# A change to a kernel

A Trainium2 kernel in raw Bass. Each change is traced through the code before it is run; then its result is given, and at the end why.

## The inputs

From the reference program:

~~~python
kernel_name = 'mk_sandwich_d1_jaxref_r4_07a4d1'
_drawn_inputs = setup_inputs
def setup_inputs(seed: int=0):
    np.random.seed(seed)
    _w = jnp.asarray
    def _L0_attn_setup():
        import jax, jax.numpy as jnp
        import numpy as np
        from jax import lax
        BLOCK_LEN = 128
        NEG_INF = -1000000000.0
        key = jax.random.key(seed)
        ks = jax.random.split(key, 8)
        N, L, Dm = (2, 2048, 1024)
        W, H, dh = (256, 16, 64)
        s = lambda fan: 1.0 / np.sqrt(fan)
        return {'inputs': jax.random.normal(ks[0], (N, L, Dm), jnp.float32), 'conv_w': jax.random.normal(ks[1], (3, Dm, 3 * W), jnp.float32) * s(3 * Dm), 'conv_b': jnp.zeros((3 * W,), jnp.float32), 'wq': jax.random.normal(ks[2], (W, H, dh), jnp.float32) * s(W), 'bq': jnp.zeros((H, dh), jnp.float32), 'wk': jax.random.normal(ks[3], (W, H, dh), jnp.float32) * s(W), 'bk': jnp.zeros((H, dh), jnp.float32), 'wv': jax.random.normal(ks[4], (W, H, dh), jnp.float32) * s(W), 'bv': jnp.zeros((H, dh), jnp.float32), 'wo': jax.random.normal(ks[5], (H, dh, W), jnp.float32) * s(H * dh), 'bo': jnp.zeros((W,), jnp.float32), 'proj_w': jax.random.normal(ks[6], (W, Dm), jnp.float32) * s(W), 'proj_b': jnp.zeros((Dm,), jnp.float32)}
    _L0_attn_in = _L0_attn_setup()
    def _L0_ffn_setup():
        import jax, jax.numpy as jnp
        import numpy as np
        LORA_R = 16
        SCALE = 16.0 / np.sqrt(16.0)
        NUM_EXPERTS = 4
        TOP_K = 2
        IN_F = 1024
        OUT_F = 1024
        key = jax.random.key(seed)
        k_x, k_a, k_b, k_r = jax.random.split(key, 4)
        x = jax.random.normal(k_x, (2, 512, IN_F), dtype=jnp.float32)
        A = jax.random.normal(k_a, (NUM_EXPERTS, LORA_R, IN_F), dtype=jnp.float32) * (1.0 / np.sqrt(IN_F))
        B = jax.random.normal(k_b, (NUM_EXPERTS, OUT_F, LORA_R), dtype=jnp.float32) * 0.02
        Wr = jax.random.normal(k_r, (NUM_EXPERTS, IN_F), dtype=jnp.float32) * 0.02
        return {'x': x, 'A': A, 'B': B, 'Wr': Wr}
    _L0_ffn_in = _L0_ffn_setup()
    _d = {'L0_attn_inputs': _L0_attn_in['inputs'], 'L0_attn_conv_w': _L0_attn_in['conv_w'], 'L0_attn_conv_b': _L0_attn_in['conv_b'], 'L0_attn_wq': _L0_attn_in['wq'], 'L0_attn_bq': _L0_attn_in['bq'], 'L0_attn_wk': _L0_attn_in['wk'], 'L0_attn_bk': _L0_attn_in['bk'], 'L0_attn_wv': _L0_attn_in['wv'], 'L0_attn_bv': _L0_attn_in['bv'], 'L0_attn_wo': _L0_attn_in['wo'], 'L0_attn_bo': _L0_attn_in['bo'], 'L0_attn_proj_w': _L0_attn_in['proj_w'], 'L0_attn_proj_b': _L0_attn_in['proj_b'], 'L0_ffn_A': _L0_ffn_in['A'], 'L0_ffn_B': _L0_ffn_in['B'], 'L0_ffn_Wr': _L0_ffn_in['Wr']}
    _x0 = _d['L0_attn_inputs']
    _d['L0_attn_inputs'] = jax.random.normal(jax.random.fold_in(jax.random.key(seed), 1), (4, 512, 1024), dtype=_x0.dtype)
    del _x0
    return _d
def setup_inputs(seed=0):
    import zlib
    import numpy as np
    out = dict(_drawn_inputs(seed))
    spreads = {'L0_attn_conv_b': (0.0, 0.1),
     'L0_attn_bq': (0.0, 0.1),
     'L0_attn_bk': (0.0, 0.1),
     'L0_attn_bv': (0.0, 0.1),
     'L0_attn_bo': (0.0, 0.1),
     'L0_attn_proj_b': (0.0, 0.1)}
    factors = {}
    for name, (base, spread) in spreads.items():
        noise = np.random.default_rng([zlib.crc32(name.encode()), seed]).standard_normal(out[name].shape)
        drawn = base * np.exp(spread * noise) if base else spread * noise
        out[name] = jnp.asarray(drawn.astype(out[name].dtype))
    for name, factor in factors.items():
        out[name] = (out[name] * factor).astype(out[name].dtype)
    return out
~~~

## The kernel

This version passes the check below. Parts that the changes do not touch are left out, as marked.

~~~python
import concourse.bass as bass
from concourse import mybir
from contextlib import ExitStack
F32 = mybir.dt.float32
I32 = mybir.dt.int32
F32R = mybir.dt.float32r
ALU = mybir.AluOpType
ACT = mybir.ActivationFunctionType
AX = mybir.AxisListType
P = 128
NB, L, D = 4, 512, 1024
TB = L // P
KD = D // P
W = 256
KW = W // P
NC = 3 * KW
# ... lines 17 to 21 left out
H, DH = 16, 64
HP = H // 2
E, R = 4, 16
ER = E * R
# ... lines 26 to 29 left out
NEWTON_STEPS = 3
QK_SCALE = 1.0 / DH ** 0.5
NEG_INF = -1e9 / QK_SCALE
CHUNK = 512
# ... lines 34 to 37 left out
RAW_SLOTS, SPLIT_SLOTS = 4, 7
SUM_LEAD = 1
# ... lines 40 to 60 stand in the diff
FILL = {HP: 3, HP + 1: 2, HP + 2: 3}
def slot_order(b, turn):
# ... lines 63 to 67 left out
def side(b):
    plan = {}
# ... lines 70 to 74 left out
def chunk_names():
    names = []
    def conv_names(b, a, z):
        for s in range(a, z):
# ... lines 79 to 85 stand in the diff
        done = 0
        names.extend(("v", b, 0, kt) for kt in range(KW))
        for i in range(HP + LAG):
            if i >= LAG:
                names.append(("wo", b, i - LAG))
            if i == 0:
                names.extend(("v", b, 1, kt) for kt in range(KW))
            if i < HP:
                names.append(("qk", b, i))
# ... lines 95 to 110 stand in the diff
    return comes_again(CHUNKS[k]) and CHUNKS[k][1] > 0
SUMMED = [k for k, name in enumerate(CHUNKS) if is_summed(name)]
WHOLE = [k for k in range(len(CHUNKS)) if is_whole(k)]
LOADED = [k for k, name in enumerate(CHUNKS) if not is_summed(name) and not is_whole(k)]
KEPT = {}
# ... lines 116 to 121 stand in the diff
    if name[:2] != ("conv", 0):
        return False
    _, b, c, j, half = name
    turn = C_ORDER.index(c)
    return turn * SLOTS + slot_order(b, turn).index((j, half)) in LOW_ON_DVE_FIRST
class Plan:
    def __init__(self):
        self.stages, self.known = [], set()
# ... lines 130 to 136 stand in the diff
        self.stages.append(stage)
        self.known.add(stage)
    def at(self, name):
        return [s[1:] for s in self.stages if s[0] == name]
    def later(self, ticks, step):
        self.pending.append((self.clock + ticks, step))
    def tick(self):
# ... lines 144 to 146 left out
        for _, step in due:
# ... lines 148 to 151 left out
    def take(self, use, kind, *freed):
        turns = self.turns[kind]
        n = len(turns)
        turns.append(freed)
        self.bank[use] = kind, n % 2, turns[n - 2] if n >= 2 else None
# ... lines 157 to 176 left out
    def split_chunks(self, upto):
# ... lines 178 to 182 left out
        while self.split <= min(upto, len(CHUNKS) - 1):
            k = self.split
            if k >= SPLIT_SLOTS and ("used", k - SPLIT_SLOTS) not in self.known:
                break
            self.split += 1
# ... lines 188 to 198 stand in the diff
    def std(self, norm, b, t0, n):
        self.put("std", norm, b, t0, n)
    def next_x(self, b, t):
        if b + 2 < NB:
            self.put("load_x", b + 2, t)
    def next_stats(self, b, t):
# ... lines 205 to 221 left out
        for kt in range(KW):
# ... lines 223 to 236 left out
    def attend(self, b, h):
        self.take(("attend", b, h), "stream", "o_low", b, h)
        self.put("attend", b, h)
    def project_wo(self, b, h):
        if h == 0:
# ... lines 242 to 256 stand in the diff
        self.later(1, lambda: self.put("add_norm2", b, t0))
    def norm3(self, b, t0, lag=NORM3_LAG):
        self.put("x1_stats", b, t0)
        self.std("ln3", b, t0, PR)
        self.later(lag, lambda: self.put("scale3", b, t0))
    def lora_turn(self, b, t):
        for half in range(2):
            self.take(("lora_turn", b, t, half), "turn", "x3_t", b, t, half)
        self.put("lora_turn", b, t)
    def lora_mid(self, b, t):
# ... lines 267 to 274 left out
    def lora_out(self, b, t0, kinds=("side", "turn")):
        for t, kind in zip((t0, t0 + 1), kinds):
# ... lines 277 to 285 left out
        plan = side(b - 1)
# ... lines 287 to 297 left out
    def make(self):
        put = self.put
# ... lines 300 to 310 left out
        for kt in range(KD):
# ... lines 312 to 327 left out
        for b in range(NB):
            more = b + 1 < NB
            self.conv_chunks(b, done, ALL)
            done = 0
# ... lines 332 to 340 stand in the diff
                    self.project_wo(b, i - LAG)
                if more and 2 <= i <= HP:
# ... lines 343 to 373 left out
                if i < HP:
                    self.project_qk(b, i, 0)
                    self.project_qk(b, i, 1)
# ... lines 377 to 382 stand in the diff
                    self.conv_chunks(b + 1, done, done + FILL[i])
                    done += FILL[i]
            put("finish_wo", b)
# ... lines 386 to 393 left out
class Signal:
    def __init__(self, sem, events):
        self.sem, self.count, self.raised = sem, {e: i + 1 for i, e in enumerate(events)}, 0
    def __call__(self, *event):
        return self.sem, self.count[event]
    def __contains__(self, event):
        return event in self.count
    def now(self, *event):
        self.raised += 1
        assert self.count[event] == self.raised, event
        return self.sem, 1
# ... lines 405 to 414 left out
        self.engine, self.seen = engine, {}
    def wait_ge(self, sem, value):
        if self.seen.get(sem.name, 0) < value:
            self.engine.wait_ge(sem, value)
            self.seen[sem.name] = value
def build(nc, x, conv_w, wq, wk, wv, wo, proj_w, biases, proj_b, aw, b_t, out):
    with ExitStack() as ctx:
        def sb(name, shape, dt=F32):
            return ctx.enter_context(nc.sbuf_tensor(name, shape, dt))
        def sem(name):
            return ctx.enter_context(nc.semaphore(name))
        ident = sb("ident", [P, P])
        mask = sb("mask", [P, P])
        bias = sb("bias", [P, NC + 3 * HP + KW])
# ... lines 429 to 435 left out
        w_pair = [sb(f"w_pair{i}", [P, 2, CHUNK], F32R) for i in range(SPLIT_SLOTS)]
# ... lines 437 to 456 left out
        work = [sb(f"work{t}", [P, D]) for t in range(TB)]
        y = [v[:, t, :] for t in range(TB)]
        x3_t = prob_t[:, :, :].rearrange("p g (k n) -> p (g k) n", n=P)
# ... lines 460 to 465 left out
        norms = {}
# ... lines 467 to 471 left out
        logits = sb("logits", [P, PR, E])
        above = sb("above", [P, PR, E, E])
        tied = sb("tied", [P, PR, E, E])
        before = sb("before", [P, PR, E, E])
# ... lines 476 to 482 left out
        mid_t = sb("mid_t", [P, PR, P], F32R)
        bank = [ctx.enter_context(nc.psum_tensor(f"bank{i}", [P, 512], F32)) for i in range(8)]
        score_banks, wo_banks = bank[2:4], bank[6:8]
        conv_banks = [bank[2:4], bank[0:2]]
        banks_of = {"stream": bank[0:2], "v": bank[2:4], "turn": bank[4:6], "side": bank[6:8]}
        kept_pairs = nc.dram_tensor("kept_pairs", (len(KEPT), P, 2, CHUNK), F32, kind="Internal").ap()
        plan = Plan()
        stages, at = plan.stages, plan.at
# ... lines 491 to 497 left out
        def raw_of(k):
            if k in SUMMED:
                return sums[SUMMED.index(k) % SUMS]
# ... lines 501 to 508 stand in the diff
        tiles_by_half = lambda name: [(b, t, half) for b, t in at(name) for half in range(2)]
        heads = lambda name: [(b, h, g) for b, h in at(name) for g in range(2)]
        x_turned = Signal(sem("x_turned"), at("turn_x"))
        chunk_used = Signal(sem("chunk_used"), plan.over)
        v_part = Signal(sem("v_part"), [s for s in at("project_v") if s[2] < TB - 1])
        q_part = Signal(sem("q_part"), [(b, h) for b, h, j in at("project_qk") if j == 0])
# ... lines 515 to 521 stand in the diff
        delta = Signal(sem("delta"), [(b, t, j) for b, t in pairs("lora_out") for j in range(2)])
        x_scaled_act = Signal(sem("x_scaled_act"), [s for s in at("scale_x") if s[1] < TB // 2])
        xt_full = Signal(sem("xt_full"), at("copy_x"))
        f_high = Signal(sem("f_high"), at("x_hi"))
        split_high = Signal(sem("split_high"), at("split"))
# ... lines 527 to 529 left out
        q_out = Signal(sem("q_out"), [(b, h) for b, h, j in at("project_qk") if j == 0])
# ... lines 531 to 542 stand in the diff
                "x_stats": lambda b, t: [("ln1", b, t)],
                "proj_bias": lambda b, t, n: [("ln2", b, t, n)],
# ... lines 545 to 551 stand in the diff
        f_low = Signal(sem("f_low"), at("x_lo"))
        filters = [CHUNKS[k][2:] + (k,) for (k,) in at("sum")]
# ... lines 554 to 557 left out
        split_low_dve = Signal(sem("split_low_dve"), [(k,) for (k,) in at("split") if low_on_dve(k)])
# ... lines 559 to 561 left out
        k_out = Signal(sem("k_out"), [(b, h) for b, h, j in at("project_qk") if j == 1])
# ... lines 563 to 565 left out
        prob_t_full = Signal(sem("prob_t_full"), heads("turn_prob"))
# ... lines 567 to 578 stand in the diff
        pad_done = Signal(sem("pad_done"), [(i, col) for i in range(2) for col in (0, L + 1)])
        before_steps = Signal(sem("before_steps"), [(i,) for i in range(E)])
        filt_pool = Signal(sem("filt_pool"), at("filter_x"))
# ... lines 582 to 589 stand in the diff
        s_tap1 = [sem(f"s_tap1_{h}") for h in range(HALVES)]
        s_small, s_lora = sem("s_small"), sem("s_lora")
        s_whole = [sem(f"s_whole{i}") for i in range(SPLIT_SLOTS)]
        s_kept = [sem(f"s_kept{i}") for i in range(SPLIT_SLOTS)]
        raw_full, work_full, stored, tap1_full = Arrival(), Arrival(), Arrival(), Arrival()
        whole_full, pair_kept = Arrival(), Arrival()
        for stage, *a in stages:
# ... lines 597 to 610 left out
            elif stage == "store":
                for t in (a[1], a[1] + 1):
                    stored.expect(s_out[t], a[0], t)
# ... lines 614 to 631 stand in the diff
            def take(use):
                kind, i, freed = plan.bank[use]
                if freed:
                    w.wait_ge(*bank_free(*freed))
                return banks_of[kind][i]
            def drained(use):
                for freed in plan.drain[use]:
                    w.wait_ge(*bank_free(*freed))
            def use_chunk(*name):
                k = NUMBER[name]
                if is_whole(k):
                    w.wait_ge(*whole_full(k))
                else:
                    w.wait_ge(*split_high(k))
                    w.wait_ge(*split_low(k))
                return k, w_hi[k % SPLIT_SLOTS], w_lo[k % SPLIT_SLOTS]
# ... lines 648 to 728 left out
            def attend(b, h):
                acc = take(("attend", b, h))
                for g in range(2):
                    head = (2 * h + g) * DH
                    w.wait_ge(*prob_t_full(b, h, g))
                    for t in range(TB):
                        w.wait_ge(*v_out(b, head // 512, t))
                        toks = slice(t * P, (t + 1) * P)
                        ins = pe.matmul(acc[g * DH:(g + 1) * DH, toks], v[:, t, head:head + DH], prob_t[:, g, toks], start=True, stop=True)
                    ins.then_inc(*attended.now(b, h, g))
            def project_wo(b, h):
                if h == 0:
                    drained(("project_wo", b))
                k, wh, wl = use_chunk("wo", b, h)
                w.wait_ge(*o_low_done(b, h))
                for m in range(KW):
# ... lines 745 to 760 stand in the diff
                for half in range(2):
                    dst = take(("lora_turn", b, t, half))
                    for i in range(4):
                        kt = half * 4 + i
                        ins = pe.transpose(dst[:, i * P:(i + 1) * P], y[t][:, kt * P:(kt + 1) * P], ident[:, :])
                    ins.then_inc(*x3_turned.now(b, t, half))
            def lora_mid(b, t):
                acc = take(("lora_mid", b, t))
                for kt in range(KD):
                    w.wait_ge(*x3_t_full(b, t, kt // 4))
                    ins = pe.matmul(acc[:, 0:ER + E], x3_t[:, kt, :], aw_sb[:, kt, :], start=kt == 0, stop=kt == KD - 1)
# ... lines 772 to 795 left out
        def scalar_program(act):
            w = Waits(act)
            def scale_row(norm, b, t0, t, dst, src):
                _, rr, nmr = norms[norm]
                w.wait_ge(*std_done(norm, b, t0))
                return act.activation(dst, src, ACT.Identity, bias=nmr[:, t:t + 1], scale=rr[:, t:t + 1])
# ... lines 802 to 831 left out
            def conv_out_(b, turn):
# ... lines 833 to 842 left out
                else:
                    act.activation(m12[:, 0, :], inner_bank[:, 0:L2], ACT.Copy)
                    ins = act.activation(m12[:, 1, :], m2_bank[:, L2:L], ACT.Copy)
                ins.then_inc(*m12_out.now(b, turn))
# ... lines 847 to 854 left out
            def project_v(b, n, t):
# ... lines 856 to 862 stand in the diff
                    kind, i, _ = plan.bank["project_qk", b, h, j]
# ... lines 864 to 866 left out
                    act.activation(q_t[:, :], banks_of[kind][i][:, :], ACT.Identity, bias=head_bias(0, h)).then_inc(*q_out.now(b, h))
            def exp(b, h, g, part):
                w.wait_ge(*ntop_done(b, h, g))
                for t in range(part * TB // 2, (part + 1) * TB // 2):
                    ins = act.activation(prob[:, g, t, :], prob[:, g, t, :], ACT.Exp, bias=ntop[:, g, t:t + 1], scale=QK_SCALE,
                                         accum_out=total[:, g, t:t + 1])
                if part:
                    ins.then_inc(*exp_done.now(b, h, g))
            def attend(b, h):
                kind, i, _ = plan.bank["attend", b, h]
# ... lines 877 to 879 left out
                act.activation(o_hi[:, :], banks_of[kind][i][:, :], ACT.Identity, bias=head_bias(2, h)).then_inc(*o_high.now(b, h))
            def finish_wo(b):
# ... lines 882 to 890 stand in the diff
            def lora_turn(b, t):
                for half in range(2):
                    kind, i, _ = plan.bank["lora_turn", b, t, half]
                    w.wait_ge(*x3_turned(b, t, half))
                    if t:
                        w.wait_ge(*mid_done(b, t - 1))
                    act.activation(x3_t[:, half * 4:(half + 1) * 4, :], banks_of[kind][i][:, :].rearrange("p (k n) -> p k n", n=P),
                                   ACT.Copy).then_inc(*x3_t_full.now(b, t, half))
            def gates(b, t0):
                w.wait_ge(*shifted(b, t0))
                act.activation(gexp[:, :, :], gexp[:, :, :], ACT.Exp).then_inc(*gexp_done.now(b, t0))
            def turn_mid(b, t0):
                kind, i, _ = plan.bank["turn_mid", b, t0]
                w.wait_ge(*mid_turned(b, t0))
# ... lines 905 to 918 stand in the diff
                if stage in run:
                    run[stage](*args)
        def vector_program(dve):
            w = Waits(dve)
            def std(norm, b, t0, n):
                mv, rr, nmr = norms[norm]
                ts = slice(t0, t0 + n)
                r, h, u = rr[:, ts], varh[:, ts], newton[:, ts]
                step = [0]
                def link(ins):
                    event = (norm, b, t0, n, step[0])
                    ins.then_inc(*std_steps.now(*event))
                    w.wait_ge(*std_steps(*event))
                    step[0] += 1
                for t in range(t0, t0 + n):
                    if norm in ("ln1", "ln3"):
                        w.wait_ge(*stats_done(norm, b, t))
                    else:
                        w.wait_ge(*stats_done(norm, b, t, 1))
                for t in range(t0, t0 + n):
                    ins = dve.bn_aggr(mv[:, t, :], stats[:, t, :, :])
                link(ins)
                link(dve.tensor_scalar(h, mv[:, ts, 1], EPS, 0.5, ALU.add, ALU.mult))
                link(dve.tensor_scalar(r.bitcast(I32), h.bitcast(I32), -0.5, GUESS, ALU.mult, ALU.add))
                for _ in range(NEWTON_STEPS):
# ... lines 944 to 951 stand in the diff
            def x_stats(b, t):
                w.wait_ge(*work_full("x", b, t))
                both_halves(t, work[t]).then_inc(*stats_done.now("ln1", b, t))
            def scale_x(b, t):
                if t >= TB // 2:
                    _, rr, nmr = norms["ln1"]
                    w.wait_ge(*std_done("ln1", b, 0))
                    dve.tensor_scalar(work[t][:, :], work[t][:, :], rr[:, t:t + 1], nmr[:, t:t + 1],
                                      ALU.mult, ALU.add).then_inc(*x_scaled_dve.now(b, t))
# ... lines 961 to 1066 left out
            def finish_wo(b):
                for m in range(KW):
                    w.wait_ge(*po_high(b, m))
                    dve.scalar_tensor_tensor(out=po_lo[:, m, :], in0=wo_banks[m][:, :], scalar=out_bias(m), in1=po_hi[:, m, :].bitcast(F32),
                                             op0=ALU.add, op1=ALU.subtract).then_inc(*po_low_done.now(b, m))
            def proj_bias(b, t, n):
                kind, i, _ = plan.bank["project_out", b, t, n]
                half = y[t][:, n * 512:(n + 1) * 512]
                w.wait_ge(*proj_done(b, t, n))
                w.wait_ge(*attended(b, HP - 1, 1))
                dve.tensor_tensor(half, banks_of[kind][i][:, :], projb[:, n * 512:(n + 1) * 512], ALU.add).then_inc(*attn_out.now(b, t, n))
# ... lines 1078 to 1088 stand in the diff
                    both_halves(t, work[t]).then_inc(*stats_done.now("ln3", b, t))
            def mid_out(b, t):
                kind, n, _ = plan.bank["lora_mid", b, t]
                acc, i = banks_of[kind][n], t % PR
                w.wait_ge(*mid_done(b, t))
                if (b, t) >= (0, PR):
                    at_b, at_pair = back(TB // PR, b, t // PR, 1)
                    w.wait_ge(*mid2_full(at_b, at_pair * PR))
                dve.tensor_copy(mid[:, i, :], acc[:, 0:ER])
                dve.tensor_copy(logits[:, i, :], acc[:, ER:ER + E]).then_inc(*logits_out.now(b, t))
            def gates(b, t0):
# ... lines 1100 to 1104 left out
                def link(ins):
                    event = (b, t0, step[0])
                    ins.then_inc(*gate_steps.now(*event))
                    w.wait_ge(*gate_steps(*event))
                    step[0] += 1
# ... lines 1110 to 1131 left out
            def lora_out(b, t0):
                for t in (t0, t0 + 1):
                    for j in range(2):
                        kind, i, _ = plan.bank["lora_out", b, t, j]
# ... lines 1136 to 1145 stand in the diff
                "project_qk": project_qk, "scores": scores, "normalise": normalise, "turn_prob": turn_prob, "attend": attend,
                "finish_wo": finish_wo, "proj_bias": proj_bias, "add_norm2": add_norm2, "x1_stats": x1_stats, "mid_out": mid_out,
                "gates": gates, "lora_out": lora_out, "out_scale": out_scale,
# ... lines 1149 to 1152 left out
        def gpsimd_program(pool):
# ... lines 1154 to 1181 left out
            def split(k):
                if not low_on_dve(k):
                    n = width_of(k)
                    hi, lo = w_hi[k % SPLIT_SLOTS][:, 0:n], w_lo[k % SPLIT_SLOTS][:, 0:n]
                    w.wait_ge(*split_high(k))
# ... lines 1187 to 1193 left out
            def normalise(b, h, g):
                w.wait_ge(*rtotal_done(b, h, g))
# ... lines 1196 to 1215 stand in the diff
                    run[stage](*args)
        def sync_program(sp):
            w = Waits(sp)
# ... lines 1219 to 1223 left out
            def bring(k):
                i, n, first = k % SPLIT_SLOTS, width_of(k), KEPT[weights_of(CHUNKS[k])]
                w.wait_ge(*chunk_used(k - SPLIT_SLOTS))
                if k - SPLIT_SLOTS in KEPT.values():
# ... lines 1228 to 1238 stand in the diff
                slot, full = raw_slots[n % RAW_SLOTS], s_raw[n % RAW_SLOTS]
                if n >= RAW_SLOTS:
                    earlier = LOADED[n - RAW_SLOTS]
                    w.wait_ge(*split_high(earlier))
                    w.wait_ge(*split_low(earlier))
                    if CHUNKS[earlier][:2] == ("conv", 0):
                        _, _, c, j, half = CHUNKS[earlier]
                        w.wait_ge(*(outer_full if j else outer_kept)(c, half))
                by_tile = slot[:, :].rearrange("p (k n) -> p k n", k=HALF)
                if name[0] == "conv":
                    _, b, c, j, half = name
                    if j == 0:
                        sp.dma_start(by_tile, tap_half(0, c, half)).then_inc(full, 16)
                    else:
                        sp.dma_start(by_tile, tap_half(2, c, half)).then_inc(full, 16)
                elif name[0] == "v":
# ... lines 1255 to 1261 stand in the diff
                else:
                    for j, weights in enumerate((wq, wk)):
                        sp.dma_start(by_tile[:, j * KW:(j + 1) * KW, :], columns_of(weights, name[2] * P, P)).then_inc(full, 16)
            def load_tap1(c):
# ... lines 1266 to 1270 left out
            def load_x(b, t):
                if b >= 2:
                    w.wait_ge(*stored(b - 2, t))
                elif b:
                    w.wait_ge(*x_turned(0, KD - 1))
                sp.dma_start(work[t][:, :], x[b * TB + t]).then_inc(s_work[t], 16)
# ... lines 1277 to 1282 stand in the diff
                sp.dma_start(projb[:, :], proj_b).then_inc(s_small, 16)
                sp.dma_start(aw_sb[:, :, :], aw.rearrange("(k p) n -> p k n", p=P)).then_inc(s_small, 16)
# ... lines 1285 to 1297 stand in the diff
                    run[stage](*args)
            for t in range(TB):
                w.wait_ge(*stored(NB - 1, t))
# ... lines 1301 to 1332 left out
~~~

## The check

Each version is built for the chip and then run in the instruction-level simulator with its race detector on. The run must end, and the outputs must be finite and agree with the reference within bounds. A version can fail by a data race, a semaphore race, a deadlock, NaN or inf, wrong values, a read of memory that it has not written, or a refusal by the build. The simulator fills memory that was never written with NaN and refuses most reads of bytes that still belong to an earlier tile.

## Change 1, to the kernel above

~~~diff
--- before.py
+++ after.py
@@ -40,21 +40,19 @@
 PR = 2
 SUMS = 3
 LOW_ON_DVE_FIRST = {1, 2, 5, 8, 11, 12, 15, 19, 20, 21, 23, 25, 29, 35, 36, 37, 40, 42, 46, 47}
-LEAD = 5
+LEAD, KEEP_LEAD = 5, 2
 NORM3_LAG, OUT_LAG, STORE_LAG = 1, 4, 1
 LAG = 3
 SIDE = [
-    (9, "project_out", 0, 0), (9, "project_out", 0, 1), (10, "project_out", 2, 0), (11, "add_norm2", 0), (11, "project_out", 2, 1),
-    (16, "add_norm2", 2), (16, "norm3", 0), (20, "lora_turn", 0), (23, "norm3", 2), (23, "lora_mid", 0),
-    (23, "lora_turn", 1), (25, "lora_mid", 1), (26, "lora_turn", 2), (28, "gates", 0), (28, "lora_mid", 2),
-    (29, "lora_turn", 3), (30, "turn_mid", 0), (31, "lora_mid", 3), (33, "lora_out", 0), (35, "gates", 2),
-    (37, "turn_mid", 2), (38, "lora_out", 2), (38, "next_x", 0), (38, "next_x", 1), (43, "next_x", 2),
-    (44, "next_stats", 0), (44, "next_stats", 1), (44, "next_x", 3), (46, "next_stats", 2),
+    (9, "project_out"), (10, "add_norm2", 0), (12, "add_norm2", 2), (14, "norm3", 0), (18, "norm3", 2),
+    (24, "lora_turn", 0), (25, "lora_mid", 0), (26, "lora_turn", 1), (27, "lora_mid", 1), (29, "gates", 0),
+    (30, "lora_turn", 2), (31, "lora_mid", 2), (32, "lora_turn", 3), (33, "lora_mid", 3), (35, "turn_mid", 0),
+    (35, "gates", 2), (36, "lora_out", 0), (41, "turn_mid", 2), (42, "lora_out", 2),
+    (44, "next_x", 0), (44, "next_x", 1), (47, "next_x", 2), (47, "next_x", 3), (47, "next_stats", 0), (47, "next_stats", 1),
 ]
 TAIL = [
-    ("project_out", 0, 0), ("project_out", 0, 1), ("add_norm2", 0), ("project_out", 2, 0, "stream", 0), ("tick",),
-    ("norm3", 0, 3), ("project_out", 2, 1, "turn", 2), ("tick",), ("tick",), ("tick",), ("lora_turn", 0), ("lora_mid", 0),
-    ("add_norm2", 2), ("tick",), ("lora_turn", 1), ("norm3", 2, 2), ("tick",), ("lora_mid", 1), ("tick",), ("gates", 0),
+    ("project_out", ("side", "side", "stream", "stream")), ("add_norm2", 0), ("tick",), ("norm3", 0, 1), ("add_norm2", 2), ("tick",),
+    ("norm3", 2, 1), ("lora_turn", 0), ("lora_mid", 0), ("tick",), ("lora_turn", 1), ("lora_mid", 1), ("tick",), ("gates", 0),
     ("lora_turn", 2), ("lora_mid", 2), ("lora_turn", 3), ("lora_mid", 3), ("tick",), ("turn_mid", 0), ("gates", 2),
     ("lora_out", 0, ("side", "v")), ("turn_mid", 2), ("lora_out", 2, ("stream", "turn")),
 ]
@@ -79,7 +77,7 @@
             names.append(("conv", b, C_ORDER[s // SLOTS], *slot_order(b, s // SLOTS)[s % SLOTS]))
             for stage, args in side(b - 1).get(s, []):
                 if stage == "project_out":
-                    names.extend(("proj",) + args + (kt,) for kt in range(KW))
+                    names.extend(("proj", b - 1, n, kt) for n in range(2) for kt in range(KW))
     done = 0
     for b in range(NB):
         conv_names(b, done, ALL)
@@ -95,16 +93,14 @@
             if b + 1 < NB and i in FILL:
                 conv_names(b + 1, done, done + FILL[i])
                 done += FILL[i]
-    for stage, *args in TAIL:
-        if stage == "project_out":
-            names.extend(("proj", NB - 1, *args[:2], kt) for kt in range(KW))
+    names.extend(("proj", NB - 1, n, kt) for n in range(2) for kt in range(KW))
     return names
 CHUNKS = chunk_names()
 NUMBER = {name: k for k, name in enumerate(CHUNKS)}
 def is_summed(name):
     return name[0] == "conv" and name[1] == 0 and name[3] in (1, 2)
 def weights_of(name):
-    return name[:1] + (name[3:] if name[0] == "proj" else name[2:])
+    return name[:1] + name[2:]
 def comes_again(name):
     return name[0] != "conv" or name[3] in (1, 2)
 def is_whole(k):
@@ -116,6 +112,7 @@
 for k, name in enumerate(CHUNKS):
     if comes_again(name):
         KEPT.setdefault(weights_of(name), k)
+KEEP = list(KEPT.values())
 KEPT_AT = {weights: i for i, weights in enumerate(KEPT)}
 def low_on_dve(k):
     name = CHUNKS[k]
@@ -130,7 +127,7 @@
         self.clock, self.pending = 0, []
         self.turns = {"stream": [], "v": [], "turn": [], "side": []}
         self.bank, self.drain = {}, {}
-        self.loaded = self.brought = self.split = self.added = 0
+        self.kept = self.loaded = self.brought = self.split = self.added = 0
         self.over = []
         self.make()
     def put(self, *stage):
@@ -188,11 +185,12 @@
             if not is_whole(k):
                 self.put("split", k)
             self.load_chunks()
-            if k in KEPT.values():
-                self.put("keep", k)
     def use_chunk(self, *name, over=True):
         k = NUMBER[name]
         self.split_chunks(k + LEAD)
+        while self.kept < len(KEEP) and KEEP[self.kept] <= k + KEEP_LEAD:
+            self.put("keep", KEEP[self.kept])
+            self.kept += 1
         if over:
             self.over.append((k,))
             self.known.add(("used", k))
@@ -242,15 +240,13 @@
             self.drained(("project_wo", b), "side")
         self.use_chunk("wo", b, h)
         self.put("project_wo", b, h)
-    def project_out(self, b, t0, n, kind="side", lag=0):
-        for t in (t0, t0 + 1):
-            self.take(("project_out", b, t, n), kind, "attn_out", b, t, n)
-            for kt in range(KW):
-                self.use_chunk("proj", b, t0, n, kt, over=t > t0)
-            self.put("project_out", b, t0, t, n)
-            if lag:
-                self.later(lag, lambda t=t: self.put("proj_bias", b, t, n))
-            else:
+    def project_out(self, b, kinds=("side",) * TB):
+        for t, kind in enumerate(kinds):
+            for n in range(2):
+                self.take(("project_out", b, t, n), kind, "attn_out", b, t, n)
+                for kt in range(KW):
+                    self.use_chunk("proj", b, n, kt, over=t == TB - 1)
+                self.put("project_out", b, t, n)
                 self.put("proj_bias", b, t, n)
     def add_norm2(self, b, t0):
         self.std("ln2", b, t0, PR)
@@ -332,9 +328,6 @@
             for t in range(TB):
                 self.tick()
                 self.project_v(b, 0, t)
-                if more and t == 3:
-                    put("x_stats", b + 1, TB - 1)
-                    self.std("ln1", b + 1, 0, TB)
             self.settle()
             for i in range(HP + LAG):
                 if i >= LAG:
@@ -377,6 +370,9 @@
                     if more and i:
                         put("filter_x", b + 1, i)
                 if i == 0 and more:
+                    for t in (TB - 2, TB - 1):
+                        put("x_stats", b + 1, t)
+                    self.std("ln1", b + 1, 0, TB)
                     for t in range(TB):
                         put("scale_x", b + 1, t)
                 if more and i in FILL:
@@ -501,8 +497,6 @@
             return raw_slots[LOADED.index(k) % RAW_SLOTS]
         def width_of(k):
             return KW * P if CHUNKS[k][0] == "wo" else CHUNK
-        def adds_on_dve(b, t):
-            return b == NB - 1 and t % 2 == 1
         def back(size, b, i, by):
             return divmod(b * size + i - by, size)
         pairs = lambda name: [(b, t) for b, t0 in at(name) for t in (t0, t0 + 1)]
@@ -515,7 +509,7 @@
         scored = Signal(sem("scored"), heads("scores"))
         prob_turned = Signal(sem("prob_turned"), heads("turn_prob"))
         attended = Signal(sem("attended"), heads("attend"))
-        proj_part = Signal(sem("proj_part"), [(b, t, n) for b, t0, t, n in at("project_out") if t == t0])
+        proj_part = Signal(sem("proj_part"), [s for s in at("project_out") if s[1] < TB - 1])
         x3_turned = Signal(sem("x3_turned"), tiles_by_half("lora_turn"))
         mid_done = Signal(sem("mid_done"), at("lora_mid"))
         mid_turned = Signal(sem("mid_turned"), at("turn_mid"))
@@ -531,12 +525,11 @@
         exp_done = Signal(sem("exp_done"), [s[:3] for s in at("exp") if s[3] == 1])
         o_high = Signal(sem("o_high"), at("attend"))
         po_high = Signal(sem("po_high"), [(b, m) for (b,) in at("finish_wo") for m in range(KW)])
-        ln2_done = Signal(sem("ln2_done"), pairs("add_norm2"))
         ln3_done = Signal(sem("ln3_done"), pairs("scale3"))
         x3_t_full = Signal(sem("x3_t_full"), tiles_by_half("lora_turn"))
         gexp_done = Signal(sem("gexp_done"), at("gates"))
         mid_t_full = Signal(sem("mid_t_full"), at("turn_mid"))
-        ln4_done = Signal(sem("ln4_done"), [(b, t, j) for b, t in pairs("out_scale") for j in range(2)])
+        moe_done = Signal(sem("moe_done"), pairs("out_scale"))
         lora_high = Signal(sem("lora_high"), [(i,) for i in range(2)])
         stats_done = Signal(sem("stats_done"), [
             e for s in stages for e in {
@@ -545,7 +538,7 @@
                 "x1_stats": lambda b, t0: [("ln3", b, t) for t in (t0, t0 + 1)],
                 "lora_out": lambda b, t0: [("ln4", b, t, j) for t in (t0, t0 + 1) for j in range(2)],
             }.get(s[0], lambda *a: [])(*s[1:])])
-        std_steps = Signal(sem("std_steps"), [s + (i,) for s in at("std") for i in range(3 + 3 * NEWTON_STEPS)])
+        std_steps = Signal(sem("std_steps"), [s + (i,) for s in at("std") for i in range(3 + 3 * NEWTON_STEPS + (s[0] == "ln4"))])
         std_done = Signal(sem("std_done"), [s[:3] for s in at("std")])
         x_scaled_dve = Signal(sem("x_scaled_dve"), [s for s in at("scale_x") if s[1] >= TB // 2])
         filt_dve = Signal(sem("filt_dve"), at("filter_x"))
@@ -567,12 +560,12 @@
         o_low_done = Signal(sem("o_low_done"), at("attend"))
         po_low_done = Signal(sem("po_low_done"), [(b, m) for (b,) in at("finish_wo") for m in range(KW)])
         attn_out = Signal(sem("attn_out"), at("proj_bias"))
-        x1_dve = Signal(sem("x1_dve"), [s for s in pairs("add_norm2") if adds_on_dve(*s)])
+        x1_done = Signal(sem("x1_done"), pairs("add_norm2"))
         logits_out = Signal(sem("logits_out"), at("mid_out"))
         gate_steps = Signal(sem("gate_steps"), [s + (i,) for s in at("gates") for i in range(11)])
         shifted = Signal(sem("shifted"), at("gates"))
         mid2_full = Signal(sem("mid2_full"), at("gates"))
-        moe_dve = Signal(sem("moe_dve"), [s for s in pairs("out_scale") if adds_on_dve(*s)])
+        ln4_added = Signal(sem("ln4_added"), [(b, t, j) for b, t in pairs("out_scale") for j in range(2)])
         lora_low = Signal(sem("lora_low"), [(i,) for i in range(2)])
         ident_steps = Signal(sem("ident_steps"), [("zero",), ("full",)])
         mask_steps = Signal(sem("mask_steps"), [("zero",), ("full",)])
@@ -582,8 +575,6 @@
         split_low_pool = Signal(sem("split_low_pool"), [(k,) for (k,) in at("split") if not low_on_dve(k)])
         m12_summed = Signal(sem("m12_summed"), [s + (i,) for s in at("conv_out") for i in range(2)])
         prob_full = Signal(sem("prob_full"), at("normalise"))
-        x1_pool = Signal(sem("x1_pool"), [s for s in pairs("add_norm2") if not adds_on_dve(*s)])
-        moe_pool = Signal(sem("moe_pool"), [s for s in pairs("out_scale") if not adds_on_dve(*s)])
         s_raw = [sem(f"s_raw{i}") for i in range(RAW_SLOTS)]
         s_work = [sem(f"s_work{t}") for t in range(TB)]
         s_out = [sem(f"s_out{t}") for t in range(TB)]
@@ -614,18 +605,16 @@
         x_scaled = lambda b, t: x_scaled_act(b, t) if t < TB // 2 else x_scaled_dve(b, t)
         split_low = lambda k: split_low_dve(k) if low_on_dve(k) else split_low_pool(k)
         raw_ready = lambda k: sum_full(k) if k in SUMMED else raw_full(k)
-        x1_done = lambda b, t: x1_dve(b, t) if adds_on_dve(b, t) else x1_pool(b, t)
-        moe_done = lambda b, t: moe_dve(b, t) if adds_on_dve(b, t) else moe_pool(b, t)
         conv_done = lambda b, turn: chunk_used(NUMBER["conv", b, C_ORDER[turn], J_ORDER[-1], HALVES - 1])
         v_full = lambda b, n, t: v_part(b, n, t) if t < TB - 1 else chunk_used(NUMBER["v", b, n, KW - 1])
         qk_done = lambda b, h, j: chunk_used(NUMBER["qk", b, h]) if j else q_part(b, h)
         wo_done = lambda b, h: chunk_used(NUMBER["wo", b, h])
-        proj_done = lambda b, t, n: chunk_used(NUMBER["proj", b, t - 1, n, KW - 1]) if t % PR else proj_part(b, t, n)
+        proj_done = lambda b, t, n: proj_part(b, t, n) if t < TB - 1 else chunk_used(NUMBER["proj", b, n, KW - 1])
         c_turn = lambda c: C_ORDER.index(c)
         def bank_free(kind, *event):
             return {
                 "xt": xt_full, "v_out": v_out, "q_out": q_out, "k_out": k_out, "prob_t": prob_t_full, "o_low": o_low_done,
-                "attn_out": attn_out, "x3_t": x3_t_full, "logits": logits_out, "mid_t": mid_t_full, "ln4": ln4_done,
+                "attn_out": attn_out, "x3_t": x3_t_full, "logits": logits_out, "mid_t": mid_t_full, "ln4": ln4_added,
             }[kind](*event)
         def tensor_program(pe):
             w = Waits(pe)
@@ -745,16 +734,16 @@
                     cols = slice(m * P, (m + 1) * P)
                     ins = mm3(wo_banks[m][:, :], wh[:, cols], wl[:, cols], o_hi[:, :], o_lo[:, :], h == 0, h == HP - 1)
                 ins.then_inc(*chunk_used.now(k))
-            def project_out(b, t0, t, n):
+            def project_out(b, t, n):
                 acc = take(("project_out", b, t, n))
                 toks = slice(t * P, (t + 1) * P)
                 for kt in range(KW):
-                    k, wh, wl = use_chunk("proj", b, t0, n, kt)
+                    k, wh, wl = use_chunk("proj", b, n, kt)
                     w.wait_ge(*po_low_done(b, kt))
                     ins = mm3(acc[:, :], po_hi[:, kt, toks], po_lo[:, kt, toks], wh[:, :], wl[:, :], kt == 0, kt == KW - 1)
-                    if t > t0:
+                    if t == TB - 1:
                         ins.then_inc(*chunk_used.now(k))
-                if t == t0:
+                if t < TB - 1:
                     ins.then_inc(*proj_part.now(b, t, n))
             def lora_turn(b, t):
                 w.wait_ge(*ln3_done(b, t))
@@ -856,7 +845,7 @@
                 kind, i, _ = plan.bank["project_v", b, n, t]
                 w.wait_ge(*v_full(b, n, t))
                 if b:
-                    w.wait_ge(*moe_done(b - 1, t))
+                    w.wait_ge(*x3_turned(b - 1, t, 1))
                 act.activation(v[:, t, n * 512:(n + 1) * 512], banks_of[kind][i][:, :], ACT.Copy).then_inc(*v_out.now(b, n, t))
             def project_qk(b, h, j):
                 if j == 0:
@@ -882,9 +871,6 @@
                 for m in range(KW):
                     w.wait_ge(*wo_done(b, HP - 1))
                     act.activation(po_hi[:, m, :], wo_banks[m][:, :], ACT.Identity, bias=out_bias(m)).then_inc(*po_high.now(b, m))
-            def add_norm2(b, t0):
-                for t in (t0, t0 + 1):
-                    scale_row("ln2", b, t0, t, y[t], y[t]).then_inc(*ln2_done.now(b, t))
             def scale3(b, t0):
                 for t in (t0, t0 + 1):
                     scale_row("ln3", b, t0, t, y[t], work[t][:, :]).then_inc(*ln3_done.now(b, t))
@@ -905,14 +891,23 @@
                 act.activation(mid_t[:, :, :], banks_of[kind][i][:, 0:PR * P].rearrange("p (t n) -> p t n", n=P),
                                ACT.Copy).then_inc(*mid_t_full.now(b, t0))
             def out_scale(b, t0):
+                _, _, nmr = norms["ln4"]
                 for t in (t0, t0 + 1):
-                    for j in range(2):
-                        kind, i, _ = plan.bank["lora_out", b, t, j]
-                        scale_row("ln4", b, t0, t, y[t][:, j * 512:(j + 1) * 512], banks_of[kind][i][:, :]).then_inc(*ln4_done.now(b, t, j))
+                    w.wait_ge(*ln4_added(b, t, 1))
+                    act.activation(work[t][:, :], work[t][:, :], ACT.Identity, bias=nmr[:, t:t + 1]).then_inc(*moe_done.now(b, t))
+            def store(b, t0):
+                for t in (t0, t0 + 1):
+                    w.wait_ge(*moe_done(b, t))
+                    act.dma_start(out[b * TB + t], work[t][:, :]).then_inc(s_out[t], 16)
+            def keep(k):
+                i, n = k % SPLIT_SLOTS, width_of(k)
+                w.wait_ge(*split_high(k))
+                w.wait_ge(*split_low(k))
+                act.dma_start(kept_pairs[KEPT_AT[weights_of(CHUNKS[k])], :, :, 0:n], w_pair[i][:, :, 0:n].bitcast(F32)).then_inc(s_kept[i], 16)
             run = {
                 "scale_x": scale_x, "small_on_act": small_on_act, "copy_x": copy_x, "x_hi": x_hi, "split": split,
                 "lora_weights": lora_weights, "conv_out": conv_out_, "conv_split": conv_split, "project_v": project_v,
-                "project_qk": project_qk, "exp": exp, "attend": attend, "finish_wo": finish_wo, "add_norm2": add_norm2,
+                "project_qk": project_qk, "exp": exp, "attend": attend, "finish_wo": finish_wo, "keep": keep, "store": store,
                 "scale3": scale3, "lora_turn": lora_turn, "gates": gates, "turn_mid": turn_mid, "out_scale": out_scale,
             }
             for stage, *args in stages:
@@ -944,8 +939,11 @@
                     link(dve.tensor_tensor(u, r, r, ALU.mult))
                     link(dve.tensor_tensor(u, u, h, ALU.mult))
                     link(dve.scalar_tensor_tensor(out=r, in0=u, scalar=1.5, in1=r, op0=ALU.subtract, op1=ALU.mult))
-                dve.scalar_tensor_tensor(out=nmr[:, ts], in0=mv[:, ts, 0], scalar=-1.0, in1=r,
-                                         op0=ALU.mult, op1=ALU.mult).then_inc(*std_done.now(norm, b, t0))
+                ins = dve.scalar_tensor_tensor(out=nmr[:, ts], in0=mv[:, ts, 0], scalar=-1.0, in1=r, op0=ALU.mult, op1=ALU.mult)
+                if norm == "ln4":
+                    link(ins)
+                    ins = dve.tensor_tensor(nmr[:, ts], nmr[:, ts], norms["ln2"][2][:, ts], ALU.add)
+                ins.then_inc(*std_done.now(norm, b, t0))
             def both_halves(t, src):
                 dve.bn_stats(stats[:, t, 0, :], src[:, 0:512])
                 return dve.bn_stats(stats[:, t, 1, :], src[:, 512:1024])
@@ -1078,11 +1076,12 @@
                 w.wait_ge(*attn_out(b, t, n))
                 dve.bn_stats(stats[:, t, n, :], half).then_inc(*stats_done.now("ln2", b, t, n))
             def add_norm2(b, t0):
+                _, rr, _ = norms["ln2"]
+                w.wait_ge(*std_done("ln2", b, t0))
                 for t in (t0, t0 + 1):
-                    if adds_on_dve(b, t):
-                        w.wait_ge(*work_full("residual", b, t))
-                        w.wait_ge(*ln2_done(b, t))
-                        dve.tensor_tensor(work[t][:, :], work[t][:, :], y[t], ALU.add).then_inc(*x1_dve.now(b, t))
+                    w.wait_ge(*work_full("residual", b, t))
+                    dve.scalar_tensor_tensor(out=work[t][:, :], in0=y[t], scalar=rr[:, t:t + 1], in1=work[t][:, :],
+                                             op0=ALU.mult, op1=ALU.add).then_inc(*x1_done.now(b, t))
             def x1_stats(b, t0):
                 for t in (t0, t0 + 1):
                     w.wait_ge(*x1_done(b, t))
@@ -1136,10 +1135,14 @@
                         w.wait_ge(*delta(b, t, j))
                         dve.bn_stats(stats[:, t, j, :], banks_of[kind][i][:, :]).then_inc(*stats_done.now("ln4", b, t, j))
             def out_scale(b, t0):
+                _, rr, _ = norms["ln4"]
+                w.wait_ge(*std_done("ln4", b, t0))
                 for t in (t0, t0 + 1):
-                    if adds_on_dve(b, t):
-                        w.wait_ge(*ln4_done(b, t, 1))
-                        dve.tensor_tensor(work[t][:, :], work[t][:, :], y[t], ALU.add).then_inc(*moe_dve.now(b, t))
+                    for j in range(2):
+                        kind, i, _ = plan.bank["lora_out", b, t, j]
+                        half = work[t][:, j * 512:(j + 1) * 512]
+                        dve.scalar_tensor_tensor(out=half, in0=banks_of[kind][i][:, :], scalar=rr[:, t:t + 1], in1=half,
+                                                 op0=ALU.mult, op1=ALU.add).then_inc(*ln4_added.now(b, t, j))
             run = {
                 "std": std, "x_stats": x_stats, "scale_x": scale_x, "filter_x": filter_x, "x_lo": x_lo, "sum": sum_, "split": split,
                 "lora_weights": lora_weights, "set_up": set_up, "conv_add": conv_add, "conv_split": conv_split,
@@ -1196,20 +1199,8 @@
                 pool.tensor_tensor(prob[:, g, :, :], prob[:, g, :, :],
                                    rtotal[:, g, :].rearrange("p (t o) -> p t o", o=1).broadcast_to([P, TB, P]),
                                    ALU.mult).then_inc(*prob_full.now(b, h, g))
-            def add_norm2(b, t0):
-                for t in (t0, t0 + 1):
-                    if not adds_on_dve(b, t):
-                        w.wait_ge(*work_full("residual", b, t))
-                        w.wait_ge(*ln2_done(b, t))
-                        pool.tensor_tensor(work[t][:, :], work[t][:, :], y[t], ALU.add).then_inc(*x1_pool.now(b, t))
-            def out_scale(b, t0):
-                for t in (t0, t0 + 1):
-                    if not adds_on_dve(b, t):
-                        w.wait_ge(*ln4_done(b, t, 1))
-                        pool.tensor_tensor(work[t][:, :], work[t][:, :], y[t], ALU.add).then_inc(*moe_pool.now(b, t))
             run = {
                 "constants": constants, "filter_x": filter_x, "split": split, "conv_out": conv_out_, "normalise": normalise,
-                "add_norm2": add_norm2, "out_scale": out_scale,
             }
             for stage, *args in stages:
                 if stage in run:
@@ -1228,11 +1219,6 @@
                     w.wait_ge(*pair_kept(k - SPLIT_SLOTS))
                 w.wait_ge(*pair_kept(first))
                 sp.dma_start(w_pair[i][:, :, 0:n].bitcast(F32), kept_pairs[KEPT_AT[weights_of(CHUNKS[k])], :, :, 0:n]).then_inc(s_whole[i], 16)
-            def keep(k):
-                i, n = k % SPLIT_SLOTS, width_of(k)
-                w.wait_ge(*split_high(k))
-                w.wait_ge(*split_low(k))
-                sp.dma_start(kept_pairs[KEPT_AT[weights_of(CHUNKS[k])], :, :, 0:n], w_pair[i][:, :, 0:n].bitcast(F32)).then_inc(s_kept[i], 16)
             def load(k):
                 name = CHUNKS[k]
                 n = LOADED.index(k)
@@ -1255,7 +1241,7 @@
                     _, b, half, kt = name
                     sp.dma_start(slot[:, :], wv[kt * P:(kt + 1) * P, half * 512:(half + 1) * 512]).then_inc(full, 16)
                 elif name[0] == "proj":
-                    _, b, t0, half, kt = name
+                    _, b, half, kt = name
                     sp.dma_start(slot[:, :], proj_w[kt * P:(kt + 1) * P, half * 512:(half + 1) * 512]).then_inc(full, 16)
                 elif name[0] == "wo":
                     sp.dma_start(slot[:, 0:KW * P], wo[name[2] * P:(name[2] + 1) * P, :]).then_inc(full, 16)
@@ -1277,6 +1263,8 @@
             def load_residual(b, t):
                 if b + 1 < NB:
                     w.wait_ge(*x_turned(b + 1, KD - 1))
+                else:
+                    w.wait_ge(*stored(b - 1, t))
                 sp.dma_start(work[t][:, :], x[b * TB + t]).then_inc(s_work[t], 16)
             def setup():
                 sp.dma_start(bias[:, :], biases).then_inc(s_small, 16)
@@ -1285,13 +1273,9 @@
                 for rows in (slice(0, ER), slice(ER, 2 * ER)):
                     for i, half in enumerate(lora_raw):
                         sp.dma_start(half[rows, :], b_t[:, i * 512:(i + 1) * 512]).then_inc(s_lora, 16)
-            def store(b, t0):
-                for t in (t0, t0 + 1):
-                    w.wait_ge(*moe_done(b, t))
-                    sp.dma_start(out[b * TB + t], work[t][:, :]).then_inc(s_out[t], 16)
             run = {
-                "load": load, "bring": bring, "keep": keep, "load_tap1": load_tap1, "load_x": load_x, "load_residual": load_residual,
-                "setup": setup, "store": store,
+                "load": load, "bring": bring, "load_tap1": load_tap1, "load_x": load_x, "load_residual": load_residual,
+                "setup": setup,
             }
             for stage, *args in stages:
                 if stage in run:
~~~

### Trace

1. Hunks in order.
- `KEEP_LEAD`, new `SIDE`/`TAIL`: tick positions; `project_out` becomes one call for all tiles.
- `chunk_names`, `weights_of`: proj names lose `t0`.
- `KEEP`, `self.kept`, `use_chunk`: `keep` is put by use, not by split.
- `Plan.project_out`: loops t, n, kt; banks "side", or "stream" in the tail.
- `make`: `x_stats` for tiles 2 and 3 and `std("ln1")` move to `i == 0`.
- Signals: `x1_done`, `moe_done`, `ln4_added` replace the split adds; `std_steps` gains one for ln4.
- PE `project_out`; ACT `project_v` waits `x3_turned`; ACT loses `add_norm2`, gains `store` and `keep`; `out_scale` is split between DVE and ACT.
- DVE: `add_norm2` and `out_scale` fused with `scalar_tensor_tensor`; Pool loses both.
- SP: `keep` and `store` leave; `load_residual` gains a `stored` wait.

2. Algebra. DVE `add_norm2` writes work = y·rr2 + residual, so nmr2 is missing from x1. Does ln3 then go wrong? The missing term is one constant per token, and ln3 subtracts the token mean, so its output is unchanged. At the end, DVE adds lora·rr4, and ACT adds `nmr[:, t:t + 1]` of ln4, which `std` turned into nmr4 + nmr2. The sum is the old result. `norms["ln2"][2]` for block b is rewritten only by `std("ln2", b+1, ...)`, put after block b's ln4 on the same DVE stream.

3. `std` steps. Links: aggr 0, h 1, guess 2, Newton 3 to 11, which is 12 = 3 + 9. For ln4 the nmr write is link 12, so 13 events; `(s[0] == "ln4")` adds exactly that, since `at("std")` gives (norm, b, t0, n). The added `tensor_tensor` reads nmr4 after its link wait. It reads nmr2 after DVE's own `w.wait_ge(*std_done("ln2", b, t0))` in `add_norm2`. Both same-engine reads are therefore covered by semaphores, one of the cures that the Trainium skill's Vector engine page names for a read after write.

4. DVE `add_norm2` operands: y[t] and work[t] are SBUF starting at partition 0, rr is [P,1]. y was waited through `attn_out` in `proj_bias`, work through `work_full("residual", b, t)`, rr through `std_done`. Then `x1_stats` waits `x1_done`. ACT `scale3` overwrites y after `std_done("ln3")`, which follows `x1_stats`, so DVE's read of y is finished.

5. DVE `out_scale`: one PSUM input, one SBUF input, output equal to in1: legal. The bank was ready through `delta` before the stats. Work halves were read by ACT `scale3`; the chain `ln3_done`, PE turn, mid, `delta` orders that before the write. ACT waits `ln4_added(b, t, 1)`, and half 0 came earlier on DVE. The bank's release kind "ln4" now maps to `ln4_added`, raised by its last reader. Does ACT's read of nmr4 collide with next block's `std("ln4")`? ACT's `moe_done` precedes `store`, `stored(b, t)` precedes load_x(b+2) and so `x_turned(b+2)`, which precedes residual(b+1), which DVE waits on before its x1. For the last block, `stored(2, t)` is waited explicitly. Ordered.

6. v and y share bytes. `project_v(b)` formerly waited `moe_done(b-1, t)` because out_scale wrote y. No such write remains; the last reader is PE's half-1 transpose, and `x3_turned(b - 1, t, 1)` fires after it. Half 0 precedes on PE, whose matmuls complete in program order by the Trainium skill's TensorE page.

7. proj chunks. With base k, t=0 uses base..base+3. Only t=3 marks them over, in the order n0k0, n0k1, n1k0, n1k1, matching names and PE's `chunk_used.now(k)`. During t=0..2 the split loop stops at base+7, whose slot needs used(base); everything needed now is at most base+3. No stall. `proj_part` has t=0..2 and PE raises it once per (t, n); t=3 uses `chunk_used` of kt=1.

8. Side banks at project_out: can PE start bank 7 while `finish_wo` reads it? `project_out` makes eight side takes per middle block and four in the tail, as before, so parity is unchanged. The first acc waits `po_low_done(b, 0)`, and kt=1 waits `po_low_done(b, 1)` before the second acc. The tail's stream takes for `project_out` rise from two to four and its turn takes fall by two, keeping both parities; each take waits its freed event.

9. `keep` on ACT. At use of k, splits run toward k+5, then keeps up to k+2 are put, so split(k) precedes keep(k) on ACT. Slot reuse, split or bring of k+7, needs used(k), which is after keep(k) was put. Hence no self-wait on ACT even if the unprinted ACT split waits `pair_kept`. KEEP is ascending by construction. `bring` waits `pair_kept(first)`. The pair's halves are ready by `split_high` and `split_low`.

10. `store` on ACT waits its own `moe_done`, then raises s_out. SP's `load_x` waits `stored(b-2, t)`. Ticks: lora_out 2 at 42, scale at 46, store at 47, next_x at 47: the same gap of five as 38 to 43 before. For the last residual, store and load are now on different queues; `w.wait_ge(*stored(b - 1, t))` orders work[t]. DMA completion, not queue order, is what that wait uses, as the skill's DMA page demands.

11. Stage order in the tail: project_out, std ln2, tick puts add_norm2 0, then x1_stats 0; the next tick puts scale3 0 and add_norm2 2; x1_stats 2, lora_turn 0 follow; the third tick puts scale3 2 before lora_turn 2. Side: add_norm2 at 11 and 13, x1_stats 14 and 18, scale3 15 and 19, turns from 24. gates 0 at 29 precedes lora_mid 2 at 31, so `mid2_full` is met. turn_mid 0 stands before gates 2 at 35. lora_out 0 at 36 scales at 40, before turn_mid 2 at 41.

12. `x_stats`: tiles 0 and 1 from `next_stats`, 2 and 3 at `i == 0`, then std and scale_x in order. Previously 0 to 2 and then 3: four either way. How tiles of block 1 are reached while b is 0 is in unprinted `side`/`next_stats` lines; nothing printed shows a duplicate.

13. Dispatch tables: DVE still lists `add_norm2` and `out_scale`, ACT lists `keep`, `store`, `out_scale`; every removed signal's printed users are gone.

14. Weighing: no printed line yields a fault. The riskiest access is ACT's `keep` DMA reading a pair slot about to be reused; placement before used(k) and `pair_kept` in `bring` close the printed part. Residual doubt lies in unprinted split waits and block 1's statistics. The forecast is a pass.

Verdict before the run: it passes the check (chance of passing: 82 in 100).

### Result

The version passed the check. It also gave the right result on a Trainium2 chip.

## Why change 1 passed

A near version failed with a data race:

~~~text
RaceCondition: Single-core race (core 0)
WRITE(work0) without proper synchronization with prior op READ(work0) that updates s_out0 to 48, but this WRITE only waited on s_out0 >= 32. Both are SDMA packets (numbered per (queue, engine) ring, over the whole run, in the order their producers registered them): prior is packets on HWDGE queue of Activation (qActDynamicHW) engines 0,1,2,3,4,5,6,7,8,9,10,11,12,13,14,15 (#56 on engine 0); current is packets on HWDGE queue of SP (qSPDynamicHW) engines 0,1,2,3,4,5,6,7,8,9,10,11,12,13,14,15 (#319 on engine 0): different DMA queues, and nothing but a waited semaphore orders packets across queues. [cut]
[cut]
~~~

From that version to this one:

~~~diff
--- before.py
+++ after.py
@@ -1264,4 +1264,6 @@
                 if b + 1 < NB:
                     w.wait_ge(*x_turned(b + 1, KD - 1))
+                else:
+                    w.wait_ge(*stored(b - 1, t))
                 sp.dma_start(work[t][:, :], x[b * TB + t]).then_inc(s_work[t], 16)
             def setup():
~~~

The easiest place to break was `work[t]` in the last block, because this change moves `store` from the SP queue to `act.dma_start(out[b * TB + t], work[t][:, :])` on the Activation queue. The next write of those bytes, `load_residual`, stays on SP.

For b below 3, `w.wait_ge(*x_turned(b + 1, KD - 1))` reaches back through the load of block b + 1, which for b of 1 or 2 waited `stored(b - 1, t)`. For b = 3 no such load exists. SP's last wait on this count came from `load_x(3, t)`, which waits `stored(1, t)`, that is 32.

The added `w.wait_ge(*stored(b - 1, t))` asks for block 2's store, 16 × 3 = 48. The near version lacks only that branch. Its message shows the gap: the prior READ(work0) brings s_out0 to 48, the SP write waited only for 32, and the two are on different queues.

The rule is in the message: nothing but a waited semaphore orders packets across queues. The Trainium skill's DMA page also asks for a wait on the completion semaphore. Earlier, `sp.dma_start(out[b * TB + t], work[t][:, :])` put store and load on one SP queue. The page says a later descriptor's completion there means the earlier has finished reading; this likely protected the old kernel.

The trace in hindsight. The forecast was right. Step 10 decided it: "now on different queues", closed by the `stored(b - 1, t)` wait. Its ticks recount: 42 + 5 = 47 and 38 + 5 = 43. Step 14 named the `keep` DMA as riskiest, whereas the near run failed at the residual load, so the ranking missed the sharpest spot although the line was found.

Step 3's 13 links and step 8's tail counts for `project_out`, stream two to four and turn two to none, recount correctly. Steps 10 and 11 rest on left-out lines for when scaling and store follow `lora_out`; steps 9 and 12 mark their own gaps. The simulator pass settles the doubts over unprinted split waits and block 1's statistics for the checker; the separate chip run gave the right result there.

To carry over. When a DMA that reads a buffer moves to another engine's queue, check, the last iteration included, that each later DMA write of that buffer on a different queue waits, itself or through a chain of waits, for that read's completion.
